# A change to a kernel

A Trainium2 kernel in Tile. Each change is traced through the code before it is run; then its result is given, and at the end why.

## The kernel

This version passes the check below. Parts that the changes do not touch are left out, as marked.

~~~python
import math
from contextlib import ExitStack
import concourse.bass as bass
import concourse.tile as tile
from concourse import bass_isa, mybir
from concourse._compat import with_exitstack
from concourse.masks import make_identity
F32 = mybir.dt.float32
BF16 = mybir.dt.bfloat16
I32 = mybir.dt.int32
AF = mybir.ActivationFunctionType
ALU = mybir.AluOpType
AX = mybir.AxisListType
PSUM = bass.MemoryType.PSUM
P = 128
HALF = 512
EPS = 1e-5
# ... lines 18 to 25 stand in the diff
    adjT: bass.AP,
    w0: bass.AP,
    a0: bass.AP,
    w1: bass.AP,
    a1: bass.AP,
    w2: bass.AP,
    self_w: bass.AP,
    self_b: bass.AP,
    gamma: bass.AP,
    beta: bass.AP,
    w3: bass.AP,
    out: bass.AP,
):
    nc = tc.nc
    B, N, F = x.shape
    NB = N // P
    HB = NB // 2
    H1, _, D1 = w1.shape
    H3, _, D3 = w3.shape
    R = w2.shape[0]
    assert F == P and N == 2 * HALF and NB == 8
    assert (H1, D1, H3, D3) == (8, 16, 4, 32) and w0.shape[1] == P and w2.shape[1:] == (P, P)
    G1 = 4
    S3 = 1.0 / math.sqrt(D3)
    const = ctx.enter_context(tc.tile_pool(name="const", bufs=1))
    dram = ctx.enter_context(tc.tile_pool(name="dram", bufs=1, space=bass.MemoryType.DRAM))
    wk_pool = ctx.enter_context(tc.tile_pool(name="wk", bufs=2, space=PSUM))
    acc1_pool = ctx.enter_context(tc.tile_pool(name="acc1", bufs=2, space=PSUM))
    acc_pool = ctx.enter_context(tc.tile_pool(name="acc", bufs=2, space=PSUM))
    def psum2(name):
        return wk_pool.tile([P, 2 * HALF], F32, tag="wk", name=name)
    def psum1(pool, name):
        return pool.tile([P, HALF], F32, tag="acc", name=name)
    ident = const.tile([P, P], F32, name="ident")
    make_identity(nc, ident)
    neg_half = const.tile([P, NB], F32, name="neg_half")
    nc.gpsimd.memset(neg_half, -0.5)
    w0_sb = const.tile([P, P], F32, name="w0_sb")
    nc.sync.dma_start(out=w0_sb, in_=w0)
    w1_sb = const.tile([P, H1, D1], F32, name="w1_sb")
    nc.sync.dma_start(out=w1_sb, in_=w1.rearrange("h f o -> f h o"))
    w2_sb = const.tile([P, R - 1, P], F32, name="w2_sb")
    nc.sync.dma_start(out=w2_sb, in_=w2[1:R].rearrange("r f d -> f r d"))
    w3_sb = const.tile([P, H3, D3], F32, name="w3_sb")
    nc.sync.dma_start(out=w3_sb, in_=w3.rearrange("h f d -> f h d"))
    rows = {}
    for name, row in (("b", self_b), ("gamma", gamma), ("beta", beta)):
        rows[name] = const.tile([P, P], F32, name=f"{name}_bc")
        nc.sync.dma_start(out=rows[name], in_=row.partition_broadcast(P))
    self_wT = const.tile([P, P], F32, name="self_wT")
    wa0 = const.tile([P, 2], F32, name="wa0")
    wa1 = const.tile([P, 2 * H1], F32, name="wa1")
    with tc.tile_pool(name="prep", bufs=1) as prep:
        sw = prep.tile([P, P], F32, name="sw")
        nc.sync.dma_start(out=sw, in_=self_w)
        pt = psum2("pt_sw")
        nc.tensor.transpose(pt[:, :P], sw, ident)
        nc.vector.tensor_copy(self_wT, pt[:, :P])
        a0_bc = prep.tile([P, 2, P], F32, name="a0_bc")
        nc.sync.dma_start(
            out=a0_bc.rearrange("p k u -> p (k u)"),
            in_=a0.rearrange("k o -> (k o)").partition_broadcast(P),
        )
        t0 = prep.tile([P, 2, P], F32, name="t0")
        nc.vector.tensor_tensor(t0, a0_bc, w0_sb.unsqueeze(1).to_broadcast([P, 2, P]), ALU.mult)
        nc.vector.tensor_reduce(wa0, t0, AX.X, ALU.add)
        a1_bc = prep.tile([P, H1, 2, D1], F32, name="a1_bc")
        nc.sync.dma_start(
            out=a1_bc.rearrange("p h k d -> p (h k d)"),
            in_=a1.rearrange("h k o -> (h k o)").partition_broadcast(P),
        )
        t1 = prep.tile([P, 2, H1, D1], F32, name="t1")
        for k in range(2):
            nc.vector.tensor_tensor(t1[:, k], a1_bc[:, :, k, :], w1_sb, ALU.mult)
        nc.vector.tensor_reduce(wa1, t1.rearrange("p k h d -> p (k h) d"), AX.X, ALU.add)
    wa0_bc = const.tile([P, P], F32, name="wa0_bc")
    nc.vector.tensor_copy(wa0_bc, wa0[:, 0:1].to_broadcast([P, P]))
    wa1_bc = const.tile([P, H1, P], F32, name="wa1_bc")
    nc.vector.tensor_copy(wa1_bc, wa1[:, :H1].unsqueeze(2).to_broadcast([P, H1, P]))
    largest = const.tile([P, B * NB], F32, name="largest")
    cmax = const.tile([P, 1], F32, name="cmax")
    def blocks(t):
        return t.rearrange("p (k c) -> p k c", k=NB)
    def transposed(pool, x_nat, name, **where):
        pt = psum2(f"pt_{name}")
        for k in range(NB):
            nc.tensor.transpose(pt[:, k * P : (k + 1) * P], x_nat[:, k, :], ident)
        xT = pool.tile([P, N], F32, **({"tag": "xT"} | where), name=f"xT_{name}")
        nc.scalar.copy(xT, pt)
        return xT
    def project(xT, w, tag):
        ps = psum2(f"ps_{tag}")
        for k in range(NB):
            nc.tensor.matmul(
                ps[:, k * P : (k + 1) * P], lhsT=xT[:, k * P : (k + 1) * P], rhs=w, start=True, stop=True
            )
        return blocks(ps)
    def few_columns(pool, xT, w, cols, tag):
        ps = psum2(f"ps_{tag}")
        for k in range(NB):
            nc.tensor.matmul(
                ps[:, k * cols : (k + 1) * cols],
                lhsT=xT[:, k * P : (k + 1) * P],
                rhs=w,
                start=True,
                stop=True,
            )
        got = pool.tile([P, NB, cols], F32, tag=f"few{cols}", name=f"few_{tag}")
        nc.vector.tensor_copy(got.rearrange("p k c -> p (k c)"), ps[:, : NB * cols])
        return got
    def spread(lhsT, xT, tag):
        ps = psum2(f"ps_{tag}")
        for h in range(2):
            cols = slice(h * HALF, (h + 1) * HALF)
            nc.tensor.matmul(ps[:, cols], lhsT=lhsT, rhs=xT[:, cols], start=True, stop=True)
        return ps
    def over_partitions(pool, v, op, tag):
        got = pool.tile(list(v.shape), F32, tag=f"all{v.shape[1]}", name=f"all_{tag}")
        nc.gpsimd.partition_all_reduce(got, v, P, op)
        return got
    def layernorm(pool, small, y, tag, out_tag="nat"):
        stats = small.tile([P, NB, 6], F32, tag="stats", name=f"stats_{tag}")
        mv = small.tile([P, NB, 2], F32, tag="mv", name=f"mv_{tag}")
        for k in range(NB):
            nc.vector.bn_stats(stats[:, k, :], y[:, k, :])
            nc.vector.bn_aggr(mv[:, k, :], stats[:, k, :])
        rstd = small.tile([P, NB], F32, tag="rstd", name=f"rstd_{tag}")
        nc.vector.tensor_scalar(rstd, mv[:, :, 1], EPS, None, ALU.add)
        nc.gpsimd.tensor_tensor(rstd, rstd, neg_half, ALU.pow)
        got = pool.tile([P, NB, P], F32, tag=out_tag, name=f"ln_{tag}")
        for k in range(NB):
            nc.vector.tensor_scalar(
# ... lines 158 to 165 stand in the diff
        tc.tile_pool(name="p0", bufs=2) as p_pool,
        tc.tile_pool(name="sb0", bufs=2) as sb,
        tc.tile_pool(name="sm0", bufs=2) as small,
    ):
        def layer0(b):
            xb = sb.tile([P, NB, P], F32, tag="x", name=f"x_{b}")
            nc.sync.dma_start(out=xb, in_=natural(x[b]))
            adj = []
            for j in range(NB):
                a = adj_pool.tile([P, N], I32, tag="adj", name=f"adj0_{b}_{j}")
                nc.sync.dma_start(out=a, in_=adjT[b, j * P : (j + 1) * P, :])
                adj.append(a)
            xT = transposed(sb, xb, f"0_{b}")
            t = few_columns(small, xT, wa0[:, 1:2], 1, f"t0_{b}").rearrange("p k c -> p (k c)")
            tmax = small.tile([P, 1], F32, tag="tmax", name=f"tmax_{b}")
            nc.vector.tensor_reduce(tmax, t, AX.X, ALU.max)
            tmax = over_partitions(small, tmax, bass_isa.ReduceOp.max, f"t0_{b}")
            rel = small.tile([P, NB], F32, tag="rel", name=f"rel_{b}")
            nc.vector.tensor_scalar(rel, t, tmax, None, ALU.subtract)
            q = small.tile([P, NB], F32, tag="q", name=f"q_{b}")
            nc.scalar.activation(q, rel, AF.Exp, scale=1.0 - SLOPE)
            d = small.tile([P, NB], F32, tag="d", name=f"d_{b}")
            nc.scalar.activation(d, rel, AF.Exp, scale=SLOPE)
            s = spread(wa0_bc, xT, f"s0_{b}")
            r = sb.tile([P, N], F32, tag="r", name=f"r_{b}")
            nc.vector.tensor_scalar(r, s, tmax, 0.0, ALU.add, ALU.max)
            nc.scalar.activation(r, r, AF.Exp, scale=-(1.0 - SLOPE))
            h = project(xT, w0_sb, f"h0_{b}")
            hd = sb.tile([P, NB, P + 1], F32, tag="hd", name=f"hd_{b}")
            nc.vector.tensor_tensor(
                hd[:, :, :P], h, d.unsqueeze(2).to_broadcast([P, NB, P]), ALU.mult
            )
            nc.vector.tensor_copy(hd[:, :, P : P + 1].rearrange("p k c -> p (k c)"), d)
            p = p_pool.tile([P, NB, N], F32, tag="p", name=f"p0_{b}")
            for j in range(NB):
                nc.vector.tensor_scalar(p[:, j, :], r, q[:, j : j + 1], None, ALU.max)
                nc.vector.scalar_tensor_tensor(
                    p[:, j, :], in0=adj[j], scalar=0.0, in1=p[:, j, :], op0=ALU.is_gt, op1=ALU.mult
                )
                at = b * NB + j
                nc.vector.tensor_reduce(largest[:, at : at + 1], adj[j], AX.X, ALU.max)
            y = sb.tile([P, NB, P], F32, tag="y", name=f"y0_{b}")
            for k0 in range(0, NB, 2):
                ps = psum1(acc_pool, f"av0_{b}_{k0}").rearrange("p (k c) -> p k c", k=2)
                for k in range(2):
                    rows_i = slice((k0 + k) * P, (k0 + k + 1) * P)
                    for j in range(NB):
                        nc.tensor.matmul(
                            ps[:, k, : P + 1],
                            lhsT=p[:, j, rows_i],
                            rhs=hd[:, j, :],
                            start=j == 0,
                            stop=j == NB - 1,
                        )
                rd = small.tile([P, 2, 1], F32, tag="rd0", name=f"rd0_{b}_{k0}")
                nc.vector.reciprocal(rd, ps[:, :, P : P + 1])
                nc.vector.tensor_tensor(
                    y[:, k0 : k0 + 2, :], ps[:, :, :P], rd.to_broadcast([P, 2, P]), ALU.mult
                )
            nc.vector.scalar_tensor_tensor(y, in0=y, scalar=0.0, in1=xb, op0=ALU.max, op1=ALU.add)
            x1 = layernorm(sb, small, y, f"0_{b}")
            kept = dram.tile([N, F], F32, name=f"x1_{b}")
            nc.sync.dma_start(out=natural(kept), in_=x1)
            x1_hbm.append(kept)
        for b in range(B):
            layer0(b)
        top = small.tile([P, 1], F32, tag="top", name="top")
        nc.vector.tensor_reduce(top, largest, AX.X, ALU.max)
        nc.gpsimd.partition_all_reduce(cmax, top, P, bass_isa.ReduceOp.max)
    adj_pool = ctx.enter_context(tc.tile_pool(name="adj", bufs=8))
    sb = ctx.enter_context(tc.tile_pool(name="sb", bufs=2))
    nat1 = ctx.enter_context(tc.tile_pool(name="nat1", bufs=3))
    nat = ctx.enter_context(tc.tile_pool(name="nat", bufs=4))
    zp = ctx.enter_context(tc.tile_pool(name="z", bufs=5))
    small = ctx.enter_context(tc.tile_pool(name="sm", bufs=2))
    def lowered(bound, tag):
        low = small.tile([P, 1], F32, tag=f"low{tag[0]}", name=f"low_{tag}")
# ... lines 243 to 246 left out
        pt = psum2(f"pb_{tag}")
        for g, ps in enumerate(av):
            oT = sb.tile([P, HALF], F32, tag="oT", name=f"oT_{tag}_{g}")
# ... lines 250 to 255 left out
        x1 = nat1.tile([P, NB, P], F32, tag="nat", name=f"x1in_{b}")
        nc.sync.dma_start(out=x1, in_=natural(x1_hbm[b]))
        xT = transposed(sb, x1, f"1_{b}", tag="xT1", bufs=1)
        e = few_columns(small, xT, wa1, 2 * H1, f"e1_{b}")
        top = small.tile([P, 2 * H1], F32, tag="top1", name=f"top1_{b}")
        nc.vector.tensor_reduce(top, e.rearrange("p k c -> p c k"), AX.X, ALU.max)
        top = over_partitions(small, top, bass_isa.ReduceOp.max, f"e1_{b}")
        both = small.tile([P, H1], F32, tag="both", name=f"both_{b}")
        nc.vector.tensor_tensor(both, top[:, :H1], top[:, H1:], ALU.add)
        bound = small.tile([P, 1], F32, tag="bound1", name=f"bound1_{b}")
        nc.vector.tensor_reduce(bound, both, AX.X, ALU.max)
        low = lowered(bound, f"1_{b}")
        h = project(xT, w1_sb.rearrange("p h o -> p (h o)"), f"h1_{b}")
        hh = sb.tile([P, NB, H1, 2 * D1], F32, tag="hh", name=f"hh1_{b}")
        nc.vector.tensor_copy(hh[:, :, :, :D1], h.rearrange("p k (h o) -> p k h o", h=H1))
        nc.gpsimd.memset(hh[:, :, :, D1:], 1.0)
        kind = sb.tile([P, NB, N], BF16, tag="kind", name=f"kind_{b}")
        o = nat1.tile([P, NB, H1, D1], F32, tag="nat", name=f"o1_{b}")
        for half in range(2):
# ... lines 275 to 292 left out
            def weighted(j, g, z):
                for c in range(G1):
                    nc.tensor.matmul(
                        av[g][32 * c : 32 * c + 32, :],
                        lhsT=hh[:, j, g * G1 + c, :],
                        rhs=z[:, c, :],
                        start=j == 0,
                        stop=j == NB - 1,
                    )
            ready = None
            for j in range(NB):
                a = adj_pool.tile([P, HALF], I32, tag="adj", name=f"adj_{b}_{half}_{j}")
# ... lines 305 to 339 left out
            rd = small.tile([P, 2 * HB, G1, 1], F32, tag="rd1", name=f"rd1_{b}_{half}")
# ... lines 341 to 350 left out
        m = nat1.tile([P, NB, P], F32, tag="nat", name=f"m1_{b}")
# ... lines 352 to 358 left out
        xT = transposed(sb, x2, f"2_{b}")
        total = nat.tile([P, NB, P], F32, tag="nat", name=f"total_{b}")
# ... lines 361 to 365 left out
            y = sb.tile([P, NB, 3 * P + 2], BF16, tag="y2", name=f"y2_{b}_{r}")
            hi, mid, lo = y[:, :, :P], y[:, :, P + 2 : 2 * P + 2], y[:, :, 2 * P + 2 :]
            rest = nat.tile([P, NB, P], F32, tag="nat", name=f"rest_{b}_{r}")
# ... lines 369 to 395 left out
                rd = small.tile([P, 2, 1], F32, tag="rd2", name=f"rd2_{b}_{r}_{half}_{k0}")
# ... lines 397 to 403 left out
        ready = None
# ... lines 405 to 414 left out
        nc.gpsimd.tensor_tensor(n, n, rows["gamma"].unsqueeze(1).to_broadcast([P, NB, P]), ALU.mult)
        nc.gpsimd.tensor_tensor(n, n, rows["beta"].unsqueeze(1).to_broadcast([P, NB, P]), ALU.add)
# ... lines 417 to 419 left out
    def layer3(b, x3, kind):
        xT = transposed(sb, x3, f"3_{b}")
        w = w3_sb.rearrange("p h d -> p (h d)")
        wh = project(xT, w, f"wh_{b}").rearrange("p k (h d) -> p k h d", h=H3)
        hh = sb.tile([P, NB, H3, 2 * D3], F32, tag="hh", name=f"hh3_{b}")
        nc.vector.tensor_copy(hh[:, :, :, :D3], wh)
        nc.gpsimd.memset(hh[:, :, :, D3:], 1.0)
        sq = nat.tile([P, NB, H3, D3], F32, tag="nat", name=f"sq_{b}")
        nc.gpsimd.tensor_tensor(sq, hh[:, :, :, :D3], hh[:, :, :, :D3], ALU.mult)
        norms = small.tile([P, NB * H3], F32, tag="norms", name=f"norms_{b}")
        nc.vector.tensor_reduce(norms, sq.rearrange("p k h d -> p (k h) d"), AX.X, ALU.add)
        bound = small.tile([P, 1], F32, tag="bound3", name=f"bound3_{b}")
        nc.vector.tensor_reduce(bound, norms, AX.X, ALU.max)
        bound = over_partitions(small, bound, bass_isa.ReduceOp.max, f"3_{b}")
        nc.vector.tensor_scalar(bound, bound, S3, None, ALU.mult)
        low = lowered(bound, f"3_{b}")
        whT = sb.tile([P, N], F32, tag="whT", bufs=1, name=f"whT_{b}")
        nc.scalar.copy(whT, spread(w, xT, f"whT_{b}"))
        o = nat.tile([P, NB, H3, D3], F32, tag="nat", name=f"o3_{b}")
        for half in range(2):
            cols = slice(half * HALF, (half + 1) * HALF)
            av = [psum1(acc_pool, f"av3_{b}_{half}_{g}") for g in range(2)]
            def weighted(j, z):
                for h in range(H3):
                    c = 64 * (h % 2)
                    nc.tensor.matmul(
                        av[h // 2][c : c + 64, :],
                        lhsT=hh[:, j, h, :],
                        rhs=z[:, h, :],
                        start=j == 0,
                        stop=j == NB - 1,
                    )
            ready = None
            for j in range(NB):
                z = zp.tile([P, H3, HALF], F32, tag="z", name=f"z3_{b}_{half}_{j}")
                for g in range(2):
                    sc = psum2(f"sc_{b}_{half}_{j}_{g}")
                    for n in range(2):
                        rows_h = slice((2 * g + n) * D3, (2 * g + n + 1) * D3)
                        nc.tensor.matmul(
                            sc[:, n * HALF : (n + 1) * HALF],
                            lhsT=whT[rows_h, j * P : (j + 1) * P],
                            rhs=whT[rows_h, cols],
                            start=True,
                            stop=True,
                        )
                    nc.scalar.activation(
                        z[:, 2 * g : 2 * g + 2, :].rearrange("p h n -> p (h n)"), sc, AF.Exp, bias=low, scale=S3
                    )
                nc.vector.scalar_tensor_tensor(
                    z,
                    in0=kind[:, j, cols].unsqueeze(1).to_broadcast([P, H3, HALF]),
                    scalar=0.0,
                    in1=z,
                    op0=ALU.is_gt,
                    op1=ALU.mult,
                )
                if ready:
                    weighted(*ready)
                ready = j, z
                yield
            weighted(*ready)
            pn = back(av, f"3_{b}_{half}").rearrange("p m (c w) -> p m c w", c=2)
            rd = small.tile([P, 2 * HB, 2, 1], F32, tag="rd3", name=f"rd3_{b}_{half}")
            nc.vector.reciprocal(rd, pn[:, :, :, D3 : D3 + 1])
            for g in range(2):
                of_g = slice(g * HB, (g + 1) * HB)
                nc.vector.tensor_tensor(
                    o[:, half * HB : (half + 1) * HB, 2 * g : 2 * g + 2, :],
                    pn[:, of_g, :, :D3],
                    rd[:, of_g].to_broadcast([P, HB, 2, D3]),
                    ALU.mult,
                )
        o = o.rearrange("p k h d -> p k (h d)")
        nc.vector.tensor_tensor(o, o, x3, ALU.add)
        nc.sync.dma_start(out=natural(out[b]), in_=layernorm(nat, small, o, f"3_{b}"))
    def layers23(b, got):
        yield from layer2(b, got["x2"], got["kind"], got)
        yield from layer3(b, got["x3"], got["kind"])
    def in_turn(*works):
        works = list(works)
        while works:
            works = [w for w in works if next(w, works) is not works]
    graphs = [{} for _ in range(B)]
    in_turn(layer1(0, graphs[0]))
# ... lines 505 to 510 stand in the diff
    "L0_gnn_W",
    "L0_gnn_a",
    "L1_gnn_W",
    "L1_gnn_a",
    "L2_gnn_rel_weights",
    "L2_gnn_self_w",
    "L2_gnn_self_b",
    "L2_gnn_ln_gamma",
    "L2_gnn_ln_beta",
    "L3_gnn_W",
]
def kernel(**inputs):
    import numpy as np
    import concourse.bacc as bacc
# ... lines 525 to 542 stand in the diff
~~~

## The check

Each version is built for the chip and then run in the instruction-level simulator with its race detector on. The run must end, and the outputs must be finite and agree with the reference within bounds. A version can fail by a data race, a semaphore race, a deadlock, NaN or inf, wrong values, a read of memory that it has not written, or a refusal by the build. The simulator fills memory that was never written with NaN and refuses most reads of bytes that still belong to an earlier tile. Tile gives a tile its slot at its first write; tiles of one tag take their slots in the order in which the code first writes them, while other ready work may be reordered; a deadlock over slots is found when the kernel is built.

## Change 1, to the kernel above

~~~diff
--- before.py
+++ after.py
@@ -18,8 +18,606 @@
 SLOPE = 0.2
 DECAY = 0.1
 EXP_ROOM = 60.0
+FAR = 2.0**100
+def natural(nodes):
+    return nodes.rearrange("(k p) f -> p k f", p=P)
 @with_exitstack
-def tile_adj_resnorm(
+def tile_binary(
+    ctx: ExitStack,
+    tc: tile.TileContext,
+    x: bass.AP,
+    xT_in: bass.AP,
+    adjT: bass.AP,
+    w0: bass.AP,
+    a0: bass.AP,
+    w1: bass.AP,
+    a1: bass.AP,
+    w2: bass.AP,
+    self_w: bass.AP,
+    self_b: bass.AP,
+    gamma: bass.AP,
+    beta: bass.AP,
+    w3: bass.AP,
+    out: bass.AP,
+    wrong: bass.AP,
+):
+    nc = tc.nc
+    B, N, F = x.shape
+    NB = N // P
+    HB = NB // 2
+    H1, _, D1 = w1.shape
+    H3, _, D3 = w3.shape
+    assert F == P and N == 2 * HALF and NB == 8
+    assert (H1, D1, H3, D3) == (8, 16, 4, 32) and w0.shape[1] == P and w2.shape[1:] == (P, P)
+    G1 = 4
+    S3 = 1.0 / math.sqrt(D3)
+    SLOT = 2 * P
+    W1 = D1 + 1
+    W3 = D3 + 1
+    PAD1 = 32 - W1
+    PAD3 = 64 - W3
+    const = ctx.enter_context(tc.tile_pool(name="bconst", bufs=1))
+    dram = ctx.enter_context(tc.tile_pool(name="bdram", bufs=2, space=bass.MemoryType.DRAM))
+    wk_pool = ctx.enter_context(tc.tile_pool(name="bwk", bufs=2, space=PSUM))
+    acc1_pool = ctx.enter_context(tc.tile_pool(name="bacc1", bufs=2, space=PSUM))
+    acc_pool = ctx.enter_context(tc.tile_pool(name="bacc", bufs=2, space=PSUM))
+    def psum2(name):
+        return wk_pool.tile([P, 2 * HALF], F32, tag="wk", name=name)
+    def psum1(pool, name):
+        return pool.tile([P, HALF], F32, tag="acc", name=name)
+    ident = const.tile([P, P], F32, name="b_ident")
+    make_identity(nc, ident)
+    far = const.tile([P, P], BF16, name="far")
+    nc.vector.tensor_scalar(far, ident, -FAR, None, ALU.mult)
+    neg_half = const.tile([P, NB], F32, name="b_neg_half")
+    nc.gpsimd.memset(neg_half, -0.5)
+    neg_one = const.tile([P, 1], F32, name="neg_one")
+    nc.gpsimd.memset(neg_one, -1.0)
+    w0c = const.tile([P, P + 2], F32, name="w0c")
+    w1c = const.tile([P, P + 2 * H1], F32, name="w1c")
+    w2c = const.tile([P, 2 * P], F32, name="w2c")
+    w3c = const.tile([P, P], F32, name="w3c")
+    nc.sync.dma_start(out=w0c[:, :P], in_=w0)
+    nc.sync.dma_start(out=w1c[:, :P].rearrange("p (h o) -> p h o", h=H1), in_=w1.rearrange("h f o -> f h o"))
+    nc.sync.dma_start(out=w2c[:, P:], in_=w2[1])
+    nc.sync.dma_start(out=w3c.rearrange("p (h d) -> p h d", h=H3), in_=w3.rearrange("h f d -> f h d"))
+    rows = {}
+    for name, row in (("b", self_b), ("gamma", gamma), ("beta", beta)):
+        rows[name] = const.tile([P, P], F32, name=f"b_{name}_bc")
+        nc.sync.dma_start(out=rows[name], in_=row.partition_broadcast(P))
+    with tc.tile_pool(name="bprep", bufs=1) as prep:
+        sw = prep.tile([P, P], F32, name="b_sw")
+        nc.sync.dma_start(out=sw, in_=self_w)
+        pt = psum2("b_pt_sw")
+        nc.tensor.transpose(pt[:, :P], sw, ident)
+        nc.vector.tensor_copy(w2c[:, :P], pt[:, :P])
+        a0_bc = prep.tile([P, 2, P], F32, name="b_a0_bc")
+        nc.sync.dma_start(
+            out=a0_bc.rearrange("p k u -> p (k u)"),
+            in_=a0.rearrange("k o -> (k o)").partition_broadcast(P),
+        )
+        t0 = prep.tile([P, 2, P], F32, name="b_t0")
+        nc.vector.tensor_tensor(t0, a0_bc, w0c[:, :P].unsqueeze(1).to_broadcast([P, 2, P]), ALU.mult)
+        nc.vector.tensor_reduce(w0c[:, P:], t0, AX.X, ALU.add)
+        a1_bc = prep.tile([P, H1, 2, D1], F32, name="b_a1_bc")
+        nc.sync.dma_start(
+            out=a1_bc.rearrange("p h k d -> p (h k d)"),
+            in_=a1.rearrange("h k o -> (h k o)").partition_broadcast(P),
+        )
+        t1 = prep.tile([P, 2, H1, D1], F32, name="b_t1")
+        for k in range(2):
+            nc.vector.tensor_tensor(
+                t1[:, k], a1_bc[:, :, k, :], w1c[:, :P].rearrange("p (h o) -> p h o", h=H1), ALU.mult
+            )
+        nc.vector.tensor_reduce(w1c[:, P:], t1.rearrange("p k h d -> p (k h) d"), AX.X, ALU.add)
+    m_pool = ctx.enter_context(tc.tile_pool(name="bm", bufs=3 * NB))
+    r_pool = ctx.enter_context(tc.tile_pool(name="br", bufs=2))
+    zp = ctx.enter_context(tc.tile_pool(name="bz", bufs=9))
+    z3p = ctx.enter_context(tc.tile_pool(name="bz3", bufs=3))
+    nat = ctx.enter_context(tc.tile_pool(name="bnat", bufs=1))
+    sb = ctx.enter_context(tc.tile_pool(name="bsb", bufs=1))
+    small = ctx.enter_context(tc.tile_pool(name="bsm", bufs=2))
+    squares = const.tile([P, B * NB], F32, name="squares")
+    degrees = const.tile([P, B * NB, 1], F32, name="degrees")
+    hh1s = [const.tile([P, NB, H1 * W1 + PAD1], F32, name=f"hh1_{n}") for n in range(2)]
+    hh3 = const.tile([P, NB, H3 * W3 + PAD3], F32, name="hh3")
+    y2 = const.tile([P, NB, 3 * P + 2], BF16, name="y2")
+    for t in hh1s:
+        nc.vector.memset(t[:, :, H1 * W1 :], 0.0)
+    nc.vector.memset(hh3[:, :, : H3 * W3].rearrange("p k (h c) -> p k h c", c=W3)[:, :, :, D3:], 1.0)
+    nc.vector.memset(hh3[:, :, H3 * W3 :], 0.0)
+    nc.vector.memset(y2[:, :, P : P + 2], 1.0)
+    def blocks(t):
+        return t.rearrange("p (k c) -> p k c", k=NB)
+    def transposes(pt, parts):
+        for k, part in enumerate(parts):
+            nc.tensor.transpose(pt[:, k * P : (k + 1) * P], part, ident)
+    def products(xT, w, chunk, name):
+        ps = psum2(name)
+        cols = w.shape[1]
+        for k in range(HB):
+            at = (chunk * HB + k) * P
+            nc.tensor.matmul(
+                ps[:, k * SLOT : k * SLOT + cols], lhsT=xT[:, at : at + P], rhs=w, start=True, stop=True
+            )
+        return ps.rearrange("p (k c) -> p k c", c=SLOT)[:, :, :cols]
+    def over_partitions(v, op, tag):
+        got = small.tile(list(v.shape), F32, tag=f"all{v.shape[1]}", name=f"b_all_{tag}")
+        nc.gpsimd.partition_all_reduce(got, v, P, op)
+        return got
+    def layernorm(y, tag):
+        stats = small.tile([P, NB, 6], F32, tag="stats", name=f"b_stats_{tag}")
+        mv = small.tile([P, NB, 2], F32, tag="mv", name=f"b_mv_{tag}")
+        for k in range(NB):
+            nc.vector.bn_stats(stats[:, k, :], y[:, k, :])
+            nc.vector.bn_aggr(mv[:, k, :], stats[:, k, :])
+            if k == HB - 1:
+                yield 2
+        rstd = small.tile([P, NB], F32, tag="rstd", name=f"b_rstd_{tag}")
+        nc.vector.tensor_scalar(rstd, mv[:, :, 1], EPS, None, ALU.add)
+        nc.gpsimd.tensor_tensor(rstd, rstd, neg_half, ALU.pow)
+        yield 3
+        shift = small.tile([P, NB], F32, tag="shift", name=f"b_shift_{tag}")
+        nc.vector.scalar_tensor_tensor(
+            shift, in0=mv[:, :, 0], scalar=-1.0, in1=rstd, op0=ALU.mult, op1=ALU.mult
+        )
+        for k in range(NB):
+            nc.scalar.activation(
+                y[:, k, :], y[:, k, :], AF.Identity, bias=shift[:, k : k + 1], scale=rstd[:, k : k + 1]
+            )
+        yield 2
+    def rows_everywhere(r, count, name):
+        pt = psum2(f"rT_{name}")
+        nc.tensor.transpose(pt[: count * NB, :P], r, ident)
+        rT = sb.tile([H1 * NB, P], F32, tag="rT", name=f"rT_{name}")[: count * NB, :]
+        nc.scalar.copy(rT, pt[: count * NB, :P])
+        kept = dram.tile([count, N], F32, tag=f"r{count}", name=f"rows_{name}")
+        nc.sync.dma_start(out=kept.rearrange("h (k p) -> (h k) p", p=P), in_=rT)
+        return kept
+    graphs = [{} for _ in range(B)]
+    def load_adj(b):
+        graphs[b]["m"] = m = []
+        for j in range(NB):
+            t = m_pool.tile([P, N], BF16, tag="m", name=f"m_{b}_{j}")
+            nc.gpsimd.dma_start(out=t, in_=adjT[b, j * P : (j + 1) * P, :])
+            m.append(t)
+    def load_xT(b):
+        graphs[b]["xT"] = t = sb.tile([P, N], F32, tag="xTa", name=f"xT0_{b}")
+        nc.sync.dma_start(out=t, in_=xT_in[b])
+    def load_x(b):
+        graphs[b]["x"] = t = nat.tile([P, NB, P], F32, tag="x0", name=f"x0_{b}")
+        nc.sync.dma_start(out=t, in_=natural(x[b]))
+    def before0(b):
+        G = graphs[b]
+        load_x(b)
+        hd = sb.tile([P, NB, P + 2], F32, tag="hd", name=f"hd_{b}")
+        for chunk in range(2):
+            ps = products(G["xT"], w0c, chunk, f"h0_{b}_{chunk}")
+            nc.scalar.copy(hd[:, chunk * HB : (chunk + 1) * HB, :], ps)
+            yield 2
+        s, t = hd[:, :, P], hd[:, :, P + 1]
+        top = small.tile([P, 1], F32, tag="top0", name=f"top0_{b}")
+        nc.vector.tensor_reduce(top, t, AX.X, ALU.max)
+        top = over_partitions(top, bass_isa.ReduceOp.max, f"t0_{b}")
+        yield 2
+        rel = small.tile([P, NB], F32, tag="rel0", name=f"rel0_{b}")
+        nc.vector.tensor_scalar(rel, t, top, None, ALU.subtract)
+        r = small.tile([P, NB], F32, tag="r0", name=f"r0_{b}")
+        nc.vector.tensor_scalar(r, s, top, 0.0, ALU.add, ALU.max)
+        nc.scalar.activation(r, r, AF.Exp, scale=-(1.0 - SLOPE))
+        G["q0"] = small.tile([P, NB], F32, tag="q0", name=f"q0_{b}")
+        nc.scalar.activation(G["q0"], rel, AF.Exp, scale=1.0 - SLOPE)
+        nc.scalar.activation(hd[:, :, P], rel, AF.Exp, scale=SLOPE)
+        yield 2
+        kept = rows_everywhere(r, 1, f"0_{b}")
+        G["R0"] = sb.tile([P, N], F32, tag="R0", name=f"R0_{b}")
+        nc.sync.dma_start(out=G["R0"], in_=kept.rearrange("h n -> (h n)").partition_broadcast(P))
+        yield 2
+        for k in range(NB):
+            nc.scalar.activation(hd[:, k, :P], hd[:, k, :P], AF.Copy, scale=hd[:, k, P : P + 1])
+        G["hd"] = hd
+        yield 2
+    def layer0(b):
+        G = graphs[b]
+        hd = G["hd"]
+        y = nat.tile([P, NB, P], F32, tag="x1", bufs=2, name=f"x1_{b}")
+        for half in range(2):
+            cols = slice(half * HALF, (half + 1) * HALF)
+            av = [psum1(acc1_pool, f"av0_{b}_{half}_{n}").rearrange("p (k c) -> p k c", k=2) for n in range(2)]
+            def weighted(j, z):
+                for k in range(HB):
+                    nc.tensor.matmul(
+                        av[k // 2][:, k % 2, : P + 1],
+                        lhsT=z[:, k * P : (k + 1) * P],
+                        rhs=hd[:, j, : P + 1],
+                        start=j == 0 and k % 2 == 0,
+                        stop=j == NB - 1 and k % 2 == 1,
+                        skip_group_check=True,
+                    )
+            ready = None
+            for j in range(NB):
+                if j % 2 == 0:
+                    zz = zp.tile([P, 2, HALF], F32, tag="z", name=f"z0_{b}_{half}_{j}")
+                z = zz[:, j % 2, :]
+                nc.vector.scalar_tensor_tensor(
+                    z,
+                    in0=G["R0"][:, cols],
+                    scalar=G["q0"][:, j : j + 1],
+                    in1=G["m"][j][:, cols],
+                    op0=ALU.max,
+                    op1=ALU.mult,
+                )
+                if ready:
+                    weighted(*ready)
+                ready = j, z
+                yield 0.75
+            weighted(*ready)
+            for n in range(2):
+                rd = small.tile([P, 2, 1], F32, tag="rd0", name=f"b_rd0_{b}_{half}_{n}")
+                nc.vector.reciprocal(rd, av[n][:, :, P : P + 1])
+                for k in range(2):
+                    nc.scalar.activation(
+                        y[:, half * HB + 2 * n + k, :], av[n][:, k, :P], AF.Relu, scale=rd[:, k, :]
+                    )
+            yield 0.5
+        G["x1"] = y
+    def after0(b):
+        G = graphs[b]
+        y = G["x1"]
+        nc.vector.tensor_tensor(y, y, G["x"], ALU.add)
+        yield 2
+        yield from layernorm(y, f"0_{b}")
+    def before1(b):
+        G = graphs[b]
+        pt = psum2(f"pt1_{b}")
+        transposes(pt, [G["x1"][:, k, :] for k in range(NB)])
+        xT = sb.tile([P, N], F32, tag="xTa", name=f"xT1_{b}")
+        nc.scalar.copy(xT, pt)
+        yield 2
+        hh = G["hh1"] = hh1s[b % 2]
+        heads = hh[:, :, : H1 * W1].rearrange("p k (h c) -> p k h c", c=W1)
+        e = small.tile([P, NB, 2 * H1], F32, tag="e1", name=f"e1_{b}")
+        for chunk in range(2):
+            ks = slice(chunk * HB, (chunk + 1) * HB)
+            ps = products(xT, w1c, chunk, f"h1_{b}_{chunk}")
+            nc.scalar.copy(heads[:, ks, :, :D1], ps[:, :, :P].rearrange("p k (h o) -> p k h o", h=H1))
+            nc.scalar.copy(e[:, ks, :], ps[:, :, P:])
+            yield 2
+        if b + 1 < B:
+            load_xT(b + 1)
+        top = small.tile([P, H1], F32, tag="top1", name=f"b_top1_{b}")
+        nc.vector.tensor_reduce(top, e[:, :, H1:].rearrange("p k h -> p h k"), AX.X, ALU.max)
+        top = over_partitions(top, bass_isa.ReduceOp.max, f"e1_{b}")
+        yield 2
+        rel = small.tile([P, NB, H1], F32, tag="rel1", name=f"rel1_{b}")
+        nc.vector.tensor_tensor(rel, e[:, :, H1:], top.unsqueeze(1).to_broadcast([P, NB, H1]), ALU.subtract)
+        r = small.tile([P, H1, NB], F32, tag="r1", name=f"r1_{b}")
+        nc.vector.tensor_tensor(
+            r, e[:, :, :H1].rearrange("p k h -> p h k"), top.unsqueeze(2).to_broadcast([P, H1, NB]), ALU.add
+        )
+        nc.vector.tensor_scalar(r, r, 0.0, None, ALU.max)
+        nc.scalar.activation(r, r, AF.Exp, scale=-(1.0 - SLOPE))
+        G["q1"] = small.tile([P, NB, H1], F32, tag="q1", name=f"q1_{b}")
+        nc.scalar.activation(G["q1"], rel, AF.Exp, scale=1.0 - SLOPE)
+        nc.scalar.activation(heads[:, :, :, D1], rel, AF.Exp, scale=SLOPE)
+        yield 2
+        G["rows"] = rows_everywhere(r.rearrange("p h k -> p (h k)"), H1, f"1_{b}")
+        load_rows(b, 0)
+        nc.vector.tensor_tensor(
+            heads[:, :, :, :D1],
+            heads[:, :, :, :D1],
+            heads[:, :, :, D1:].to_broadcast([P, NB, H1, D1]),
+            ALU.mult,
+        )
+        yield 2
+    def load_rows(b, g):
+        R = r_pool.tile([P, G1, N], F32, tag="R", name=f"R1_{b}_{g}")
+        nc.sync.dma_start(
+            out=R.rearrange("p c n -> p (c n)"),
+            in_=graphs[b]["rows"][g * G1 : (g + 1) * G1, :].rearrange("h n -> (h n)").partition_broadcast(P),
+        )
+        graphs[b][f"R{g}"] = R
+    def layer1(b, g):
+        G = graphs[b]
+        R, hh = G[f"R{g}"], G["hh1"]
+        av = G[f"av1{g}"] = [psum1(acc1_pool, f"b_av1_{b}_{g}_{half}") for half in range(2)]
+        def weighted(j, zs):
+            for half in range(2):
+                for c in range(G1):
+                    at = W1 * (g * G1 + c)
+                    nc.tensor.matmul(
+                        av[half][32 * c : 32 * c + 32, :],
+                        lhsT=hh[:, j, at : at + 32],
+                        rhs=zs[c][:, half * HALF : (half + 1) * HALF],
+                        start=j == 0,
+                        stop=j == NB - 1,
+                    )
+        ready = None
+        for j in range(NB):
+            zs = []
+            for c in range(G1):
+                z = zp.tile([P, N], F32, tag="z", name=f"b_z1_{b}_{g}_{j}_{c}")
+                h = g * G1 + c
+                nc.vector.scalar_tensor_tensor(
+                    z,
+                    in0=R[:, c, :],
+                    scalar=G["q1"][:, j, h : h + 1],
+                    in1=G["m"][j],
+                    op0=ALU.max,
+                    op1=ALU.mult,
+                )
+                zs.append(z)
+                if c == 1 and ready:
+                    weighted(*ready)
+                yield 1.3
+            ready = j, zs
+        weighted(*ready)
+    def after1(b, g):
+        G = graphs[b]
+        if g == 0:
+            G["x2"] = nat.tile([P, NB, P], F32, tag="x2", bufs=2, name=f"b_x2_{b}")
+        pt = psum2(f"b_pb1_{b}_{g}")
+        for half in range(2):
+            oT = sb.tile([P, HALF], F32, tag="oT", bufs=2, name=f"b_oT1_{b}_{g}_{half}")
+            nc.scalar.copy(oT, G[f"av1{g}"][half])
+            yield 1
+            for k in range(HB):
+                at = (half * HB + k) * P
+                nc.tensor.transpose(pt[:, at : at + P], oT[:, k * P : (k + 1) * P], ident)
+        yield 1
+        pn = blocks(pt).rearrange("p k (c w) -> p k c w", c=G1)
+        rd = small.tile([P, NB, G1, 1], F32, tag="rd1", name=f"b_rd1_{b}_{g}")
+        nc.vector.reciprocal(rd, pn[:, :, :, D1 : D1 + 1])
+        nc.vector.tensor_tensor(
+            G["x2"].rearrange("p k (h d) -> p k h d", h=H1)[:, :, g * G1 : (g + 1) * G1, :],
+            pn[:, :, :, :D1],
+            rd.to_broadcast([P, NB, G1, D1]),
+            ALU.mult,
+        )
+        yield 1
+    def last1(b):
+        G = graphs[b]
+        o = G["x2"]
+        e = nat.tile([P, NB, P], F32, tag="x0", name=f"e_{b}")
+        nc.scalar.activation(e, o, AF.Exp)
+        nc.vector.scalar_tensor_tensor(o, in0=o, scalar=0.0, in1=G["x1"], op0=ALU.max, op1=ALU.add)
+        yield 2
+        nc.vector.scalar_tensor_tensor(o, in0=e, scalar=1.0, in1=o, op0=ALU.min, op1=ALU.add)
+        yield 2
+        yield from layernorm(o, f"1_{b}")
+        G["x2_done"] = True
+    def layer2(b):
+        G = graphs[b]
+        x2, m = G["x2"], G["m"]
+        pt = psum2(f"pt2_{b}")
+        transposes(pt, [x2[:, k, :] for k in range(NB)])
+        xT = sb.tile([P, N], F32, tag="xTb", name=f"b_xT2_{b}")
+        nc.scalar.copy(xT, pt)
+        yield 2
+        total = G["x3"] = nat.tile([P, NB, P], F32, tag="x3", name=f"b_x3_{b}")
+        hi, mid, lo = y2[:, :, :P], y2[:, :, P + 2 : 2 * P + 2], y2[:, :, 2 * P + 2 :]
+        for chunk in range(2):
+            ks = slice(chunk * HB, (chunk + 1) * HB)
+            ps = products(xT, w2c, chunk, f"h2_{b}_{chunk}")
+            rest = z3p.tile([P, HB, P], F32, tag="z3", name=f"b_rest_{b}_{chunk}")
+            nc.scalar.copy(hi[:, ks, :], ps[:, :, P:])
+            yield 1.5
+            nc.vector.tensor_tensor(rest, ps[:, :, P:], hi[:, ks, :], ALU.subtract)
+            nc.vector.tensor_tensor(
+                total[:, ks, :], ps[:, :, :P], rows["b"].unsqueeze(1).to_broadcast([P, HB, P]), ALU.add
+            )
+            yield 1.5
+            nc.scalar.copy(mid[:, ks, :], rest)
+            yield 1
+            nc.vector.tensor_tensor(lo[:, ks, :], rest, mid[:, ks, :], ALU.subtract)
+            yield 1
+        agg = z3p.tile([P, NB, P], F32, tag="z3", name=f"agg_{b}")
+        for k0 in range(0, NB, 2):
+            ps = psum1(acc_pool, f"b_av2_{b}_{k0}").rearrange("p (k c) -> p k c", k=2)
+            for k in range(2):
+                rows_i = slice((k0 + k) * P, (k0 + k + 1) * P)
+                for j in range(NB):
+                    for n, part in enumerate((y2[:, j, : P + 1], mid[:, j, :], lo[:, j, :])):
+                        nc.tensor.matmul(
+                            ps[:, k, : part.shape[1]],
+                            lhsT=m[j][:, rows_i],
+                            rhs=part,
+                            start=j == 0 and n == 0,
+                            stop=j == NB - 1 and n == 2,
+                            skip_group_check=True,
+                        )
+                yield 1.3
+            deg = degrees[:, b * NB + k0 : b * NB + k0 + 2, :]
+            nc.vector.tensor_scalar(deg, ps[:, :, P : P + 1], 1e-6, None, ALU.max)
+            rd = small.tile([P, 2, 1], F32, tag="rd2", name=f"b_rd2_{b}_{k0}")
+            nc.vector.reciprocal(rd, deg)
+            for k in range(2):
+                nc.scalar.activation(agg[:, k0 + k, :], ps[:, k, :P], AF.Copy, scale=rd[:, k, :])
+        nc.vector.tensor_tensor(total, total, agg, ALU.add)
+        yield 1.5
+        for j in range(HB):
+            missing(b, j)
+        yield from layernorm(total, f"2a_{b}")
+        for j in range(HB, NB):
+            missing(b, j)
+        nc.vector.tensor_tensor(total, total, rows["gamma"].unsqueeze(1).to_broadcast([P, NB, P]), ALU.mult)
+        yield 1.3
+        nc.vector.tensor_tensor(total, total, rows["beta"].unsqueeze(1).to_broadcast([P, NB, P]), ALU.add)
+        yield 1.3
+        nc.vector.scalar_tensor_tensor(total, in0=total, scalar=0.0, in1=x2, op0=ALU.max, op1=ALU.add)
+        yield 1.3
+        yield from layernorm(total, f"2b_{b}")
+    def missing(b, j):
+        m = graphs[b]["m"][j]
+        at = b * NB + j
+        nc.scalar.activation(m, m, AF.Square, bias=neg_one, accum_out=squares[:, at : at + 1])
+    def layer3(b):
+        G = graphs[b]
+        x3, gaps = G["x3"], G["m"]
+        pt = psum2(f"pt3_{b}")
+        transposes(pt, [x3[:, k, :] for k in range(NB)])
+        xT = sb.tile([P, N], F32, tag="xTb", name=f"b_xT3_{b}")
+        nc.scalar.copy(xT, pt)
+        yield 2
+        ps = psum2(f"h3_{b}")
+        for k in range(NB):
+            at = slice(k * P, (k + 1) * P)
+            nc.tensor.matmul(ps[:, at], lhsT=xT[:, at], rhs=w3c, start=True, stop=True)
+        heads = hh3[:, :, : H3 * W3].rearrange("p k (h c) -> p k h c", c=W3)[:, :, :, :D3]
+        nc.scalar.copy(heads, blocks(ps).rearrange("p k (h d) -> p k h d", h=H3))
+        yield 3
+        ps = psum2(f"whT_{b}")
+        for half in range(2):
+            cols = slice(half * HALF, (half + 1) * HALF)
+            nc.tensor.matmul(ps[:, cols], lhsT=w3c, rhs=xT[:, cols], start=True, stop=True)
+        sq = z3p.tile([P, NB, H3, D3], F32, tag="z3", name=f"b_sq_{b}")
+        nc.scalar.activation(sq, heads, AF.Square)
+        whT = sb.tile([P, N], F32, tag="xTb", name=f"b_whT_{b}")
+        nc.scalar.copy(whT, ps)
+        yield 2
+        norms = small.tile([P, NB * H3], F32, tag="norms", name=f"b_norms_{b}")
+        nc.vector.tensor_reduce(norms, sq.rearrange("p k h d -> p (k h) d"), AX.X, ALU.add)
+        bound = small.tile([P, 1], F32, tag="bound3", name=f"b_bound3_{b}")
+        nc.vector.tensor_reduce(bound, norms, AX.X, ALU.max)
+        bound = over_partitions(bound, bass_isa.ReduceOp.max, f"3_{b}")
+        low = small.tile([P, 1], F32, tag="low", name=f"b_low_{b}")
+        yield 2
+        nc.vector.tensor_scalar(low, bound, -S3, EXP_ROOM, ALU.mult, ALU.add)
+        nc.vector.tensor_scalar(low, low, 0.0, None, ALU.min)
+        o = nat.tile([P, NB, H3, D3], F32, tag="o3", name=f"b_o3_{b}")
+        for half in range(2):
+            cols = slice(half * HALF, (half + 1) * HALF)
+            av = [psum1(acc_pool, f"b_av3_{b}_{half}_{g}") for g in range(2)]
+            def weighted(j, zs):
+                for h in range(H3):
+                    c = 64 * (h % 2)
+                    nc.tensor.matmul(
+                        av[h // 2][c : c + 64, :],
+                        lhsT=hh3[:, j, W3 * h : W3 * h + 64],
+                        rhs=zs[h // 2][:, h % 2, :],
+                        start=j == 0,
+                        stop=j == NB - 1,
+                    )
+            ready = None
+            for j in range(NB):
+                sc = [psum2(f"b_sc_{b}_{half}_{j}_{g}") for g in range(2)]
+                for h in range(H3):
+                    nc.tensor.matmul(
+                        sc[h // 2][:, (h % 2) * HALF : (h % 2 + 1) * HALF],
+                        lhsT=far,
+                        rhs=gaps[j][:, cols],
+                        start=True,
+                        stop=False,
+                    )
+                for h in range(H3):
+                    rows_h = slice(h * D3, (h + 1) * D3)
+                    nc.tensor.matmul(
+                        sc[h // 2][:, (h % 2) * HALF : (h % 2 + 1) * HALF],
+                        lhsT=whT[rows_h, j * P : (j + 1) * P],
+                        rhs=whT[rows_h, cols],
+                        start=False,
+                        stop=True,
+                    )
+                zs = []
+                for g in range(2):
+                    z = z3p.tile([P, 2, HALF], F32, tag="z3", name=f"b_z3_{b}_{half}_{j}_{g}")
+                    nc.scalar.activation(z.rearrange("p h n -> p (h n)"), sc[g], AF.Exp, bias=low, scale=S3)
+                    zs.append(z)
+                yield 1.8
+                if ready:
+                    weighted(*ready)
+                ready = j, zs
+                yield 1.8
+            weighted(*ready)
+            yield 1.8
+            pt = psum2(f"b_pb3_{b}_{half}")
+            for g in range(2):
+                oT = sb.tile([P, HALF], F32, tag="oT", bufs=2, name=f"b_oT3_{b}_{half}_{g}")
+                nc.scalar.copy(oT, av[g])
+                yield 0.8
+                for k in range(HB):
+                    at = (g * HB + k) * P
+                    nc.tensor.transpose(pt[:, at : at + P], oT[:, k * P : (k + 1) * P], ident)
+            pn = blocks(pt).rearrange("p m (c w) -> p m c w", c=2)
+            rd = small.tile([P, 2 * HB, 2, 1], F32, tag="rd3", name=f"b_rd3_{b}_{half}")
+            nc.vector.reciprocal(rd, pn[:, :, :, D3 : D3 + 1])
+            for g in range(2):
+                of_g = slice(g * HB, (g + 1) * HB)
+                nc.vector.tensor_tensor(
+                    o[:, half * HB : (half + 1) * HB, 2 * g : 2 * g + 2, :],
+                    pn[:, of_g, :, :D3],
+                    rd[:, of_g].to_broadcast([P, HB, 2, D3]),
+                    ALU.mult,
+                )
+            yield 1
+        o = o.rearrange("p k h d -> p k (h d)")
+        nc.vector.tensor_tensor(o, o, x3, ALU.add)
+        yield 1.3
+        yield from layernorm(o, f"3_{b}")
+        nc.sync.dma_start(out=natural(out[b]), in_=o)
+    def beside(main, *sides):
+        side = (c for s in sides for c in s)
+        for c in main:
+            yield c
+            if next(side, None) is not None:
+                yield 0.3
+        for c in side:
+            yield c
+    def first_layers():
+        load_xT(0)
+        for b in range(min(3, B)):
+            load_adj(b)
+        yield from before0(0)
+        yield from layer0(0)
+        yield from after0(0)
+        yield from before1(0)
+        for b in range(B):
+            more = b + 1 < B
+            load_rows(b, 1)
+            sides = [after1(b - 1, 1), last1(b - 1)] if b else []
+            if more:
+                while "m" not in graphs[b + 1]:
+                    yield None
+                yield from beside(layer1(b, 0), *sides, before0(b + 1))
+                yield from beside(layer0(b + 1), after1(b, 0))
+                yield from beside(layer1(b, 1), after0(b + 1), before1(b + 1))
+            else:
+                yield from beside(layer1(b, 0), *sides)
+                yield from beside(layer1(b, 1), after1(b, 0))
+        yield from after1(B - 1, 1)
+        yield from last1(B - 1)
+    def last_layers():
+        for b in range(B):
+            while "x2_done" not in graphs[b]:
+                yield None
+            yield from layer2(b)
+            yield from layer3(b)
+            if b + 3 < B:
+                load_adj(b + 3)
+    def together(first, last, share):
+        at = [0.0, 0.0]
+        works = [first, last]
+        live = [True, True]
+        while any(live):
+            n = min((n for n in range(2) if live[n]), key=lambda n: at[n])
+            c = next(works[n], "end")
+            if c == "end":
+                live[n] = False
+            elif c is None:
+                at[n] = at[1 - n] + 0.01
+            else:
+                at[n] += c * (share if n else 1.0)
+    together(first_layers(), last_layers(), 1.0)
+    both = small.tile([P, 2], F32, tag="both", name="b_both")
+    nc.vector.tensor_reduce(both[:, 0:1], squares, AX.X, ALU.add)
+    nc.vector.tensor_reduce(both[:, 1:2], degrees.rearrange("p n c -> p (n c)"), AX.X, ALU.add)
+    more = small.tile([P, 1], F32, tag="more", name="b_more")
+    nc.vector.tensor_tensor(more, both[:, 0:1], both[:, 1:2], ALU.add)
+    nc.vector.tensor_scalar(more, more, -float(B * NB * N), None, ALU.add)
+    more = over_partitions(more, bass_isa.ReduceOp.add, "wrong")
+    nc.vector.tensor_scalar(wrong, more, 0.5, None, ALU.is_gt)
+@with_exitstack
+def tile_general(
     ctx: ExitStack,
     tc: tile.TileContext,
     x: bass.AP,
@@ -158,8 +756,6 @@
                 got[:, k, :], y[:, k, :], mv[:, k, 0:1], rstd[:, k : k + 1], ALU.subtract, ALU.mult
             )
         return got
-    def natural(nodes):
-        return nodes.rearrange("(k p) f -> p k f", p=P)
     x1_hbm = []
     with (
         tc.tile_pool(name="adj0", bufs=2 * NB) as adj_pool,
@@ -505,6 +1101,15 @@
     for b in range(B):
         next_1 = [layer1(b + 1, graphs[b + 1])] if b + 1 < B else []
         in_turn(*next_1, layers23(b, graphs[b]))
+@with_exitstack
+def tile_adj_resnorm(ctx: ExitStack, tc: tile.TileContext, x, adjT, *weights_and_out, xT):
+    nc = tc.nc
+    verdict = ctx.enter_context(tc.tile_pool(name="verdict", bufs=1))
+    wrong = verdict.tile([P, 1], I32, name="wrong")
+    tile_binary(tc, x, xT, adjT, *weights_and_out, wrong)
+    other = nc.values_load(wrong[0:1, 0:1], min_val=0, max_val=1)
+    with tc.If(other > 0):
+        tile_general(tc, x, adjT, *weights_and_out)
 _INS = [
     "x",
     "adj",
@@ -525,18 +1130,17 @@
     from concourse.bass_utils import run_bass_kernel_spmd
     nc = bacc.Bacc("TRN2", target_bir_lowering=False, num_devices=1)
     arrays, args = {}, []
+    def given(name, a):
+        a = np.ascontiguousarray(a)
+        arrays[f"in_{name}_dram"] = a
+        return nc.dram_tensor(f"in_{name}_dram", a.shape, mybir.dt.from_np(a.dtype), kind="ExternalInput").ap()
     for name in _INS:
         a = np.asarray(inputs[name])
-        if name == "adj":
-            a = a.transpose(0, 2, 1)
-        a = np.ascontiguousarray(a)
-        arrays[f"in_{name}_dram"] = a
-        args.append(
-            nc.dram_tensor(f"in_{name}_dram", a.shape, mybir.dt.from_np(a.dtype), kind="ExternalInput").ap()
-        )
-    shape = np.asarray(inputs["x"]).shape
-    args.append(nc.dram_tensor("out_dram", shape, F32, kind="ExternalOutput").ap())
+        args.append(given(name, a.transpose(0, 2, 1) if name == "adj" else a))
+    x = np.asarray(inputs["x"])
+    xT = given("xT", x.transpose(0, 2, 1))
+    args.append(nc.dram_tensor("out_dram", x.shape, F32, kind="ExternalOutput").ap())
     with tile.TileContext(nc) as tc:
-        tile_adj_resnorm(tc, *args)
+        tile_adj_resnorm(tc, *args, xT=xT)
     r = run_bass_kernel_spmd(nc, [arrays], core_ids=[0])
     return r.results[0]["out_dram"]
~~~

### Trace

1. The hunks, in order.
   - Hunk 1 adds `FAR`, a global `natural`, and the whole of `tile_binary`. Its SBUF pools are bconst, bprep, bm, br, bz, bz3, bnat, bsb and bsm. Its PSUM is `bwk` (2 slots of 2 banks), `bacc1` and `bacc` (2 slots of 1 bank each). Its DRAM pool is `bdram`, tags r1 and r8. The old body is renamed `tile_general`.
   - Hunk 2 removes the local `natural`.
   - Hunk 3 adds a wrapper with tile `wrong`, `values_load` and `tc.If`.
   - Hunk 4 passes an extra input `xT` of shape [B, F, N].

2. PSUM space: 2*2 + 2 + 2 = 8 banks, all of them. The pools close when `tile_binary` returns, so `tile_general` finds its own 8 banks free.

3. SBUF space in bytes per partition, padded to 32.
   - bconst: 5024 for identities, weights and rows, 9664 for `hh1s` (2*8*151*4), 5216 for `hh3`, 6176 for `y2`, and 512 for squares and degrees with B = 8. Sum 26592.
   - bm 24*2048 = 49152. br 2*16384 = 32768. bz 9*4096 = 36864. bz3 12288.
   - bnat: x0 4096, x1 8192, x2 8192, x3 4096, o3 4096 = 28672.
   - bsb: xTa 4096, hd 4160, R0 4096, rT 512, xTb 4096, oT 4096 = 21056.
   - bsm: about 2336 per set, twice, 4672.
   - The total is 212064, plus 32 for `wrong`: 212096. The Trainium skill's SBUF page gives 224 - 16, about 208 KiB (about 212992 bytes). It fits by 896 bytes. `bprep` (4608) closes before bm opens. B is not printed, but each extra graph costs only 64 bytes.

4. Indices of the packed heads. `at = W1 * (g * G1 + c)` has last value 17*7 = 119, and 119 + 32 = 151, the exact width. For layer 3, 33*3 + 64 = 163, again the width. Columns 17 to 31 of a slice hold the next head's values. Are they written? Yes: by `before1`'s copies, or by the memset of `t[:, :, H1 * W1 :]`. They only feed output rows nobody uses, since `pn[:, :, :, :D1]` and `D1 : D1 + 1` are read.

5. `products`: slots of 256 columns, four per tile, so two per bank. The widest w is `w2c` with 256, and no matmul crosses a bank. A second `start=True` in a bank clears bits only, and the first slot is already complete.

6. `layer0` groups: `start=j == 0 and k % 2 == 0`. At j = 0, k = 0 clears the bank's bits. Then k = 1 finds clear bits at columns 256 to 384 and overwrites. At j = 1 both add, at j = 7 both add. This is the PSUM page's first idiom, with disjoint columns. In `layer2`, k = 0 runs all 24 matmuls before k = 1 starts. The 129-column part comes first, and `mid` and `lo` add on columns 0 to 127. Correct.

7. Layer 3 masks: `missing` turns m into (m-1)^2, which is 1 for an absent edge. Its readers in layers 0 to 2 are emitted before. `far` is -2^100 on the diagonal, exact in BF16, so the first matmul gives -2^100 * gap and the second adds the score with `start=False` in the same bank. Exp gives exactly 0 there. Each bank's two writers are a full-array tile and a 32-row tile. Could they overlap in one bank? The full-array tile uses the rows the small tile needs, and three others lie between. They do not run together.

8. Slots of `z3`, 3 buffers. At j = 0 two are taken; at j = 1 g0 takes the third and g1 needs a fourth, while `weighted(0)` is later in the code. Is it a cycle? `weighted(0)` reads z of j = 0 and writes `av`, whose previous tiles have their readers emitted. It needs neither the waiting activation nor a `wk` slot, so it is ready work and frees two slots. No cycle.

9. Slots of `acc1`. In `beside(layer0(b + 1), after1(b, 0))`, `weighted(0)` writes `av[1]` after only `G["av10"][0]` has been copied; the copy of `[1]` comes later in code. That copy needs finished layer 1 matmuls and an `oT` slot. An `oT` slot is freed by the transposes that read it, and these do not depend on the blocked matmul either. The copy does not depend on the blocked matmul, so it runs. No cycle.

10. Slots of `wk`. `after1` holds `pt` over yields while layer 3 wants two `sc` tiles. `sc[0]` takes the free slot and `sc[1]` waits for `pt` or for `sc[0]`. The rest of `after1` (copy, transposes, reciprocal, product) asks for no new `wk`. With `b_pb3` and `b_pb1` both held, each again needs only its second `oT`. No cycle.

11. Tags with one slot. `xTa`: xT0 is read by `before0`, then xT1 is written in `before1`, and `load_xT(b + 1)` follows the last `products`. `xTb`: whT is first written after both matmul sets that read xT3. `x0`: e_(b-1) comes after `after0(b)` has read x0_b, and x0_(b+1) comes after last1(b-1), because the sides run in sequence. x1 has two: x1_(b+2) follows last1(b). R: R1_(b+1)_0 follows layer1(b, 0). All in order.

12. The generators. First waits for `"m" not in graphs[b + 1]`; that is filled after layer3(b-2), which needs `x2_done` of b-2, set in iteration b-1. The `None` branch moves the counter past the other stream's. The loop ends.

13. Rows through DRAM: r is [P, H1, NB], its transpose has row h*8+k, and `"h (k p) -> (h k) p"` matches. The broadcast load reads the DRAM tile, whose dependency is tracked. The load in `load_adj` casts I32 to BF16 from gpsimd, which the DMA page requires. Copy, Relu and Identity take [P,1] scales; ScalarE accepts pointer scales.

14. Layer values: `before0` reads s and t out of `hd` before column P is overwritten by exp; the max-form of weights equals the old `p`. In `last1` ELU's -1 is dropped, but layernorm follows at once and removes a constant. The printed old lines do not show layer 1's end (352 to 358 left out), so its residual cannot be compared.

15. The verdict: for 0/1 entries (m-1)^2 + m = 1, so the sum over partitions is B*N*N, and 128 * B*NB*N is the same number. `more` is near 0 and `wrong` is 0. With a non-binary adjacency m^2 - m is positive and the general path overwrites `out`. A clamp to 1e-6 stays below 0.5.

16. Weighing. No cycle, unwritten read or bank clash was found. The riskiest access is the `av[1]` write in `layer0` ahead of its predecessor's copy. `nc.scalar.copy(oT, G[f"av1{g}"][half])` closes it, since it depends on nothing blocked. The remaining risks are the 896 bytes of SBUF slack, reused tile names such as `hd_{b}`, and the branch around the general path. The forecast is a pass.

Verdict before the run: it passes the check (chance of passing: 75 in 100).

### Result

The version passed the check.

## Why change 1 passed

A near version was refused by the build:

~~~text
ValueError: Not enough space for pool "bsm" with 4.5625 kb per partition, max_allocated=0 in MemoryType.SB. There was 4.28125 kb per partition left
  Pool allocated at kernel.py:119
  line 1146, in kernel: tile_adj_resnorm(tc, *args, xT=xT)
~~~

From that version to this one:

~~~diff
--- before.py
+++ after.py
@@ -170,5 +170,5 @@
         pt = psum2(f"rT_{name}")
         nc.tensor.transpose(pt[: count * NB, :P], r, ident)
-        rT = sb.tile([count * NB, P], F32, tag=f"rT{count}", name=f"rT_{name}")
+        rT = sb.tile([H1 * NB, P], F32, tag="rT", name=f"rT_{name}")[: count * NB, :]
         nc.scalar.copy(rT, pt[: count * NB, :P])
         kept = dram.tile([count, N], F32, tag=f"r{count}", name=f"rows_{name}")
@@ -190,4 +190,5 @@
     def before0(b):
         G = graphs[b]
+        load_x(b)
         hd = sb.tile([P, NB, P + 2], F32, tag="hd", name=f"hd_{b}")
         for chunk in range(2):
@@ -565,5 +566,4 @@
     def first_layers():
         load_xT(0)
-        load_x(0)
         for b in range(min(3, B)):
             load_adj(b)
@@ -574,6 +574,4 @@
         for b in range(B):
             more = b + 1 < B
-            if more:
-                load_x(b + 1)
             load_rows(b, 1)
             sides = [after1(b - 1, 1), last1(b - 1)] if b else []
~~~

Space in SBUF was the narrowest point, and the shared `rT` slot keeps it inside. In the near version, `tag=f"rT{count}"` made two tags, rT1 for layer 0 and rT8 for layer 1. Both rows are `P` F32 wide, 512 bytes per partition, and `bsb` has `bufs=1`, which these tags do not override (only `oT` does, with `bufs=2`), so they cost 1024 bytes. Fewer partitions in the `[count * NB, P]` tile save nothing.

The message says `bsm` needs 4.5625 kb (4672 bytes) and 4.28125 kb (4384 bytes) were left, so it was 288 bytes short. The passing line `rT = sb.tile([H1 * NB, P], F32, tag="rT", ...)[: count * NB, :]` gives both users one slot and returns 512 bytes. Then 4896 bytes are left for 4672, a margin of 224.

The deciding rule comes from the message, that a pool must fit in what the earlier pools leave, together with the code's one slot for each `rT` tag. The Trainium skill's SBUF page gives about 208 KiB usable. The other printed hunks change when `load_x` is issued, not a tile size; no run shown isolates their effect on slots.

On a chip. No chip run of this version is shown, and a pass in the simulator leaves that open.

The trace in hindsight. The step that decided it is step 3, which counted `rT 512` once and `bsm` as 4672 bytes, equal to the message's 4.5625 kb. Step 3 is false in "It fits by 896 bytes": the message and the 512 bytes saved give 224. Step 16 repeats it as "the 896 bytes of SBUF slack". The trace's pool sums recount correctly with its assumed B = 8; the other 672 bytes are not explained by printed lines. B is not printed, and 672 is no multiple of 64.

Step 14 left layer 1's residual open, because the old lines for it are left out. The pass settles values for the tested inputs, and the slot doubts of steps 8 to 10 for this order of code. Step 16 ranked the `av[1]` write first; the shown failure was space.

To carry over. When a change fills SBUF almost to the limit, count `bufs` slots for each distinct tag, f-string tags included, by bytes along the free dimension, and treat a margin of under 1 KiB from such a sum as unproven.
